# A change to a kernel

A Trainium2 kernel in raw Bass. Each change is traced through the code before it is run; then its result is given, and at the end why.

## The inputs

From the reference program:

~~~python
kernel_name = 'mk_audio_tower_d1_tok_audfeat1024_r4_1b0c00'
~~~

The reference program's inputs, by name, type and shape:

~~~text
x: float32 [16, 375, 256]
L0_tok_W: float32 [256, 768]
L0_tok_b: float32 [256]
L0_attn_Wi: float32 [768, 256]
L0_attn_conv_w: float32 [384, 1, 4]
L0_attn_conv_b: float32 [384]
L0_attn_Wg: float32 [768, 384]
L0_attn_bg: float32 [768]
L0_attn_forget_base: float32 [384]
L0_attn_Wo: float32 [256, 384]
L0_ffn_w1: float32 [1024, 256]
L0_ffn_b1: float32 [1024]
L0_ffn_w2: float32 [256, 1024]
L0_ffn_b2: float32 [256]
~~~

## The kernel

This version passes the check below. Parts that the changes do not touch are left out, as marked.

~~~python
from contextlib import ExitStack
import concourse.bass as bass
from concourse import mybir
ALU = mybir.AluOpType
ACT = mybir.ActivationFunctionType
F32 = mybir.dt.float32
F32R = mybir.dt.float32r
P = 128
NSEQ = 16
T_IN = 375
DIM = 256
SHIFTS = (0, 3, 6)
T = T_IN - SHIFTS[-1]
TP = T + 1
TT = 123
NT = T // TT
KX = DIM // P
HID = 384
KH = HID // P
FF = 1024
KF = FF // P
PART = ((0, 5), (5, 8))
LAST_PART = ((0, 3), (3, 6), (6, 8))
TAPS = 4
NJ = len(SHIFTS) * KX
LN_EPS = 1e-5
BETA_EPS = 1e-6
GATE_C = -8.0
S_CONVW, S_CONVB, S_BG, S_BASE, S_B1 = 0, 12, 15, 21, 24
S_COLS = 32
SP_STEPS = 20
BANK_FG = (7, 0, 1, 5, 6, 4)
BANK_T2 = (2, 3)
BANK_TOK = (7, 0, 1)
BANK_E = (5, 6, 4, 2, 3, 1, 5, 6)
BANK_T1 = (7, 0)
BANK_T1_FIRST = (5, 6)
BANK_E_NEXT_LAST = (7, 0, 1, 2, 3, 5, 6, 4)
BANK_ATT_LAST = (7, 0, 1)
BANK_T2_LAST = (7, 0)
BANK_FFN_LAST = (7, 0, 4)
BANK_U = (7, 0, 1)
BANK_GATE = (2, 3, 4)
BANK_ATT = (5, 6, 4)
BANK_FFN = 2
def need(eng, sem, value):
    if isinstance(value, int) and value <= 0:
        return
    eng.wait_ge(sem, value)
def parts(n):
    return LAST_PART if at(n, NSEQ - 1) else PART
def e_banks(n):
    return BANK_E_NEXT_LAST if at(n, NSEQ - 2) else BANK_E
def at(i, k):
    return isinstance(i, int) and i == k
def tower(nc, xT, wtokT, wiT, wgT, woT, w1T, w2T, params, rows, out):
    with ExitStack() as ctx:
        def sb(name, shape, dt=F32):
            return ctx.enter_context(nc.sbuf_tensor(name, shape, dt))
        def sem(name):
            return ctx.enter_context(nc.semaphore(name))
        ps = ctx.enter_context(nc.psum_tensor("ps", [P, 8, 512], F32))
        tok_wh, tok_wl = sb("tok_wh", [P, NJ, DIM], F32R), sb("tok_wl", [P, NJ, DIM], F32R)
        wi_h, wi_l = sb("wi_h", [P, KX, 2 * HID], F32R), sb("wi_l", [P, KX, 2 * HID], F32R)
        wg_h, wg_l = sb("wg_h", [P, KH, 2 * HID], F32R), sb("wg_l", [P, KH, 2 * HID], F32R)
# ... lines 66 to 69 left out
        par = sb("par", [P, S_COLS])
        row = sb("row", [P, 2, DIM])
        alpha1 = sb("alpha1", [P, KF])
        alpha2 = sb("alpha2", [P, DIM])
# ... lines 74 to 85 left out
        ffn_s = sb("ffn_s", [P, NT, DIM])
        xn1, xn2 = sb("xn1", [P, NT, DIM]), sb("xn2", [P, NT, DIM])
# ... lines 88 to 94 left out
        uc = sb("uc", [P, KH, T])
# ... lines 96 to 100 left out
        beta = sb("beta", [P, KH, T])
        state = sb("state", [P, KH, T])
        y_h, y_l = sb("y_h", [P, KH, T], F32R), sb("y_l", [P, KH, T], F32R)
        g = sb("g", [P, KF, T])
        stage_c = g[:, :, :].rearrange("p a b -> p (a b)")[:, 0:KH * 2 * HID]
# ... lines 106 to 110 left out
        out_stored = [sem("out_stored0"), sem("out_stored1")]
        consts_ready, ident_zero, ident_ready, pads_ready = (
            sem("consts_ready"), sem("ident_zero"), sem("ident_ready"), sem("pads_ready"))
        w_hi, w_lo = sem("w_hi"), sem("w_lo")
        sp_step, sp_exp = sem("sp_step"), sem("sp_exp")
        sign_part, signs_ready = sem("sign_part"), sem("signs_ready")
        folded = sem("folded")
        abs_ready, alpha_sum, alpha_ready = sem("abs_ready"), sem("alpha_sum"), sem("alpha_ready")
        x_hi, x_split = sem("x_hi"), sem("x_split")
        tok_done, h_ready = sem("tok_done"), sem("h_ready")
# ... lines 121 to 123 left out
        xn1_ready, t1_done, xa_hi, xa_lo = sem("xn1_ready"), sem("t1_done"), sem("xa_hi"), sem("xa_lo")
        gi_done = sem("gi_done")
        tap0_ready, taps, u_hi, u_lo = sem("tap0_ready"), sem("taps"), sem("u_hi"), sem("u_lo")
        gate_ready = sem("gate_ready")
        fg_done, tanh_ready = sem("fg_done"), sem("tanh_ready")
        decay_ready, sq_ready, ln_ready, beta_ready = (
            sem("decay_ready"), sem("sq_ready"), sem("ln_ready"), sem("beta_ready"))
        v_ready, xt_ready, scanned, y_ready, y_hi, y_lo = (
            sem("v_ready"), sem("xt_ready"), sem("scanned"), sem("y_ready"), sem("y_hi"), sem("y_lo"))
        att_done, h2_ready = sem("att_done"), sem("h2_ready")
        xn2_ready, t2_done, xb_hi, xb_lo = sem("xn2_ready"), sem("t2_done"), sem("xb_hi"), sem("xb_lo")
        ff1_done, g_ready, g_hi, g_lo = sem("ff1_done"), sem("g_ready"), sem("g_hi"), sem("g_lo")
        ffn_done, ffn_scaled, outb_ready, out_ready = (
            sem("ffn_done"), sem("ffn_scaled"), sem("outb_ready"), sem("out_ready"))
        def raw(a):
            return a.bitcast(F32)
        def steps(eng, body):
# ... lines 141 to 144 left out
                body(2 * pair + 1, 1)
            for i in (NSEQ - 2, NSEQ - 1):
                body(i, i % 2)
        def exists(i):
            return not isinstance(i, int) or 0 <= i < NSEQ
        block = ctx.enter_context(nc.Block())
        @block.sync
        def _(sp_eng):
            def load(n, p):
                need(sp_eng, x_split, n - 1)
                sp_eng.dma_start(x_raw[:, p], xT[n]).then_inc(in_x[p], 16)
            def store(n, p):
                need(sp_eng, out_ready, n + 1)
                sp_eng.dma_start(out[n], outb[0:TT, p]).then_inc(out_stored[p], 16)
            def store_tiles(n, p):
                for t in range(NT):
# ... lines 161 to 163 left out
            for k in (0, 1):
                cols = slice(k * NJ // 2 * DIM, (k + 1) * NJ // 2 * DIM)
                sp_eng.dma_start(stage_a[:, cols], wtokT[:, cols]).then_inc(in_tok[k], 16)
            sp_eng.dma_start(stage_b[:, 0:KX * 2 * HID], wiT).then_inc(in_wi, 16)
            load(1, 1)
            sp_eng.dma_start(stage_c[:, :], wgT).then_inc(in_wg, 16)
            sp_eng.wait_ge(w_hi, 2)
            sp_eng.wait_ge(w_lo, 2)
            sp_eng.dma_start(stage_a[:, :], w1T).then_inc(in_w1, 16)
            sp_eng.wait_ge(w_hi, 4)
            sp_eng.wait_ge(w_lo, 3 + KH)
            sp_eng.dma_start(stage_c[:, 0:KH * DIM], woT).then_inc(in_wo, 16)
            sp_eng.dma_start(stage_b[:, :], w2T).then_inc(in_w2, 16)
            def body(i, p):
                if exists(i + 2):
                    load(i + 2, p)
                if exists(i - 1):
                    store(i - 1, 1 - p)
            steps(sp_eng, body)
            store_tiles(NSEQ - 1, (NSEQ - 1) % 2)
            sp_eng.wait_ge(out_stored[0], 16 * (NSEQ // 2))
            sp_eng.wait_ge(out_stored[1], 16 * (NSEQ // 2 - 1 + NT))
        @block.gpsimd
        def _(pool):
# ... lines 188 to 197 left out
            def split_x(n, p):
                pool.wait_ge(x_hi, n + 1)
                hi, lo = (x1_h, x1_l) if at(n, 1) else (x_h[:, :, :], x_l[:, :, :])
                pool.tensor_tensor(lo, x_raw[:, p], raw(hi), ALU.subtract).then_inc(x_split, 1)
            def rsqrt(n, which):
                pool.wait_ge(veps_ready[which], n + 1)
                pool.tensor_tensor(rstd[which][0:TT, :], var_eps[which][0:TT, :], mhalf[0:TT, :],
                                   ALU.pow).then_inc(rstd_ready[which], 1)
# ... lines 206 to 223 left out
            def body(i, p):
                if at(i, 1):
                    residual(0, 0)
                if exists(i + 1) and not at(i, 0):
                    rsqrt(i + 1, 0)
                if at(i, 1):
                    fold(1, stage_b, DIM)
                if exists(i + 2):
                    split_x(i + 2, p)
                if at(i, 0):
                    fold(0, stage_a, FF)
                else:
                    residual(i, p)
                if exists(i - 1):
                    finish(i - 1, 1 - p)
            def finish(n, p):
                pool.wait_ge(outb_ready, n + 1)
                pool.wait_ge(ffn_scaled, n + 1)
                pool.tensor_tensor(outb[0:TT, p], outb[0:TT, p], ffn_s[0:TT], ALU.add).then_inc(out_ready, 1)
            split_x(0, 0)
            split_x(1, 1)
            rsqrt(0, 0)
            rsqrt(1, 0)
            pool.wait_ge(tok_done, 6)
            for padded in (u_h, u_l):
                pool.memset(raw(padded[:, :, T:TP]), 0.0).then_inc(pads_ready, 1)
            pool.wait_ge(in_row, 16)
            steps(pool, body)
        @block.scalar
        def _(act):
            act.dma_start(par[:, :], params).then_inc(in_par, 16)
            act.dma_start(row[:, :, :], rows.partition_broadcast(P)).then_inc(in_row, 16)
            act.wait_ge(sp_step, 2)
            act.activation(sp[:, 2], sp[:, 1], ACT.Exp, scale=-1.0).then_inc(sp_exp, 1)
            def hi_part(dst, src, arrived):
                act.wait_ge(arrived, 16)
                act.activation(dst, src, ACT.Copy).then_inc(w_hi, 1)
            def magnitudes(k, stage):
                act.wait_ge(signs_ready, k + 1)
                act.activation(stage[:, :], stage[:, :], ACT.Abs).then_inc(abs_ready, 1)
            def x_part(n, p):
                act.wait_ge(in_x[p], 8 * (n - p) + 16)
                if not at(n, 1):
                    need(act, tok_done, 3 * n)
                dst = x1_h if at(n, 1) else x_h[:, :, :]
                act.activation(dst, x_raw[:, p], ACT.Copy).then_inc(x_hi, 1)
# ... lines 270 to 276 left out
            def xa_parts(n, banks):
                for c in range(KX):
                    act.wait_ge(t1_done, 2 * n + c + 1)
                    if c == 0:
                        need(act, gi_done, 6 * n)
                    act.activation(xa_h[:, c, 0:T], ps[:, banks[c], 0:T], ACT.Copy).then_inc(xa_hi, 1)
            def last_tap(n, chunks=range(KH)):
                for c in chunks:
                    act.wait_ge(gi_done, 6 * n + c + 1)
                    if c == 0:
                        need(act, v_ready, n)
                        need(act, u_lo, 3 * n)
                    act.activation(uc[:, c], ps[:, BANK_U[c], 0:T], ACT.Identity,
                                   scale=par[:, S_CONVW + TAPS * c + 3:S_CONVW + TAPS * c + 4],
                                   bias=par[:, S_CONVB + c:S_CONVB + c + 1]).then_inc(tap0_ready, 1)
            def gate_gelu(n, p):
                for c in range(KH):
                    act.wait_ge(gi_done, 6 * n + KH + c + 1)
                    if c == 0:
                        need(act, y_ready, n - 1)
                    act.activation(gate[:, p, c], ps[:, BANK_GATE[c], 0:T], ACT.Gelu).then_inc(gate_ready, 1)
            def u_parts(n):
                need(act, fg_done, 6 * n)
                for c in range(KH):
                    act.wait_ge(taps, 9 * n + 6 + c + 1)
                    act.activation(u_h[:, c, 0:T], uc[:, c], ACT.Copy).then_inc(u_hi, 1)
            def gates_tanh(n, ms=range(2 * KH)):
                for m in ms:
                    act.wait_ge(fg_done, 6 * n + m + 1)
                    if m == 0:
                        need(act, scanned, 3 * n)
                    if m == KH:
                        need(act, y_lo, n)
                    dst = decay[:, m] if m < KH else state[:, m - KH]
                    act.activation(dst, ps[:, BANK_FG[m], 0:T], ACT.Tanh, scale=0.5,
                                   bias=half_bg[:, m:m + 1]).then_inc(tanh_ready, 1)
            def xb_parts(n, banks=BANK_T2):
                for c in range(KX):
                    act.wait_ge(t2_done, 2 * n + c + 1)
                    if c == 0:
                        need(act, ff1_done, 8 * n)
                    act.activation(xb_h[:, c, 0:T], ps[:, banks[c], 0:T], ACT.Copy).then_inc(xb_hi, 1)
            def decays(n):
                act.preload_act_table_set("natural_log_exp_and_others")
                for c in range(KH):
                    if at(n, 0):
                        last_tap(1, [c])
                    act.wait_ge(tanh_ready, 6 * n + c + 1)
                    act.activation(decay[:, c], decay[:, c], ACT.Exp, scale=decay_c[:, c:c + 1],
                                   bias=decay_c[:, c:c + 1]).then_inc(decay_ready, 1)
                if at(n, NSEQ - 1):
                    xb_parts(n - 1)
                else:
                    act.wait_ge(decay_ready, 3 * n + 3)
                    need(act, xt_ready, n)
                    act.activation(beta[:, :, :], decay[:, :, :], ACT.Square).then_inc(sq_ready, 1)
                act.wait_ge(sq_ready, n + 1)
                act.activation(beta[:, :, :], beta[:, :, :], ACT.Ln, scale=-0.25,
                               bias=ln_bias[:, 0:1]).then_inc(ln_ready, 1)
                act.wait_ge(ln_ready, n + 1)
                act.activation(beta[:, :, :], beta[:, :, :], ACT.Exp, scale=0.5).then_inc(beta_ready, 1)
            def ffn_gelu(n, half, chunks=None):
                for c in chunks or range(*parts(n)[half]):
                    act.wait_ge(ff1_done, 8 * n + c + 1)
                    if c == parts(n)[half][0]:
                        need(act, g_lo, 2 * n if at(n, NSEQ - 1) else 2 * n - 1 + half)
                    act.activation(g[:, c], ps[:, e_banks(n)[c], 0:T], ACT.Gelu, scale=alpha1[:, c:c + 1],
                                   bias=par[:, S_B1 + c:S_B1 + c + 1]).then_inc(g_ready, 1)
            def ffn_hi(n, half):
                a, b = parts(n)[half]
                act.wait_ge(g_ready, 8 * n + b)
                need(act, ffn_done, n)
                act.activation(g_h[:, a:b], g[:, a:b],
                               ACT.Copy).then_inc(g_hi, 1)
            def y_part_chunk(n, c):
                act.wait_ge(y_ready, n + 1 + c)
                if c == 0:
                    act.wait_ge(att_done, 3 * n)
                act.activation(y_h[:, c], state[:, c], ACT.Copy).then_inc(y_hi, 1)
            def y_part(n):
                act.wait_ge(y_ready, n + 1)
                need(act, att_done, 3 * n)
                act.activation(y_h[:, :, :], state[:, :, :], ACT.Copy).then_inc(y_hi, 1)
            act.wait_ge(in_par, 16)
            xa_parts(0, BANK_T1_FIRST)
            last_tap(0)
            gate_gelu(0, 0)
            xa_parts(1, BANK_T1_FIRST)
            u_parts(0)
            hi_part(wo_h[:, :, :].rearrange("p a b -> p (a b)"), stage_c[:, 0:KH * DIM], in_wo)
            def first(i, p):
                gates_tanh(0)
                act.wait_ge(sp_step, SP_STEPS)
                decays(0)
                u_parts(1)
                gate_gelu(1, 1)
                y_part(0)
                x_part(2, 0)
                magnitudes(0, stage_a)
            def last(i, p):
                n = NSEQ - 1
                gates_tanh(n, range(KH))
                decays(n)
                gates_tanh(n, range(KH, 2 * KH))
                ffn_gelu(n - 1, 0, range(0, 3))
                y_part_chunk(n, 0)
                ffn_gelu(n - 1, 0, range(3, 4))
# ... lines 384 to 389 left out
            def body(i, p):
                if at(i, 0):
                    return first(i, p)
                if at(i, NSEQ - 1):
                    return last(i, p)
                gates_tanh(i)
                if at(i, 1):
                    magnitudes(1, stage_b)
                    decays(i)
                    xb_parts(i - 1)
                    act.wait_ge(w_lo, 4 + KH)
                    act.wait_ge(alpha_ready, 1)
                else:
                    xb_parts(i - 1)
                    decays(i)
                ffn_gelu(i - 1, 0, range(0, 4))
                xa_parts(i + 1, BANK_T1)
                ffn_gelu(i - 1, 0, range(4, 5))
                ffn_hi(i - 1, 0)
                ffn_gelu(i - 1, 1)
                y_part(i)
                last_tap(i + 1)
                ffn_hi(i - 1, 1)
                gate_gelu(i + 1, 1 - p)
                if exists(i + 2):
                    x_part(i + 2, p)
                u_parts(i + 1)
# ... lines 417 to 423 left out
        def _(dve):
# ... lines 425 to 456 left out
            def lo_part(k, dst, src, hi):
                dve.wait_ge(w_hi, k)
                dve.tensor_tensor(dst, src, raw(hi), ALU.subtract).then_inc(w_lo, 1)
            def flat(a):
                return a[:, :, :].rearrange("p a b -> p (a b)")
# ... lines 462 to 465 left out
            def signs(k, dst, stage, arrived):
                dve.wait_ge(arrived, 16)
                dve.tensor_scalar(dst, stage, 0.0, None, ALU.is_lt).then_inc(sign_part, 1)
                dve.wait_ge(sign_part, k)
                dve.scalar_tensor_tensor(out=dst, in0=stage, scalar=0.0, in1=raw(dst), op0=ALU.is_gt,
                                         op1=ALU.subtract).then_inc(signs_ready, 1)
            def add_tok(n, p):
                for t in range(NT):
                    dve.wait_ge(tok_done, 3 * n + t + 1)
                    if t == 0:
                        need(dve, outb_ready, n - 1)
                    dve.tensor_tensor(h[0:TT, p, t], ps[0:TT, BANK_TOK[t], 0:DIM], row[0:TT, 0],
                                      ALU.add).then_inc(h_ready, 1)
                    dve.wait_ge(h_ready, 3 * n + t + 1)
                    dve.bn_stats(stats[0][0:TT, t], h[0:TT, p, t]).then_inc(bn_ready[0], 1)
            def moments(n, which):
                st, mo = stats[which][0:TT], moment[which]
                dve.wait_ge(bn_ready[which], 3 * n + 3)
                dve.tensor_tensor(mo[0:TT, :, 0:2], st[:, :, 1:3], st[:, :, 4:6], ALU.add).then_inc(sums_ready[which], 1)
                dve.tensor_tensor(mo[0:TT, :, 2], st[:, :, 1], st[:, :, 4], ALU.subtract).then_inc(sums_ready[which], 1)
                dve.wait_ge(sums_ready[which], 2 * n + 2)
                dve.tensor_scalar(mo[0:TT, :, 3], mo[0:TT, :, 1], 1.0 / DIM, LN_EPS, ALU.mult,
                                  ALU.add).then_inc(terms_ready[which], 1)
                dve.scalar_tensor_tensor(out=mo[0:TT, :, 4], in0=mo[0:TT, :, 2], scalar=0.25, in1=mo[0:TT, :, 2],
                                         op0=ALU.mult, op1=ALU.mult).then_inc(terms_ready[which], 1)
                dve.tensor_scalar(mean[which][0:TT, :], mo[0:TT, :, 0], 0.5, None, ALU.mult).then_inc(
                    terms_ready[which], 1)
                dve.wait_ge(terms_ready[which], 3 * n + 3)
                dve.tensor_tensor(var_eps[which][0:TT, :], mo[0:TT, :, 3], mo[0:TT, :, 4], ALU.add).then_inc(
                    veps_ready[which], 1)
            def norm(n, p, which, xn, ready, transposed):
                dve.wait_ge(rstd_ready[which], n + 1)
                need(dve, transposed, 2 * n)
                for t in range(NT):
                    dve.tensor_scalar(xn[0:TT, t], h[0:TT, p, t], mean[which][0:TT, t:t + 1],
                                      rstd[which][0:TT, t:t + 1], ALU.subtract, ALU.mult).then_inc(ready, 1)
            def xa_low(n, banks):
                for c in range(KX):
                    dve.wait_ge(xa_hi, 2 * n + c + 1)
                    dve.tensor_tensor(xa_l[:, c, 0:T], ps[:, banks[c], 0:T], raw(xa_h[:, c, 0:T]),
                                      ALU.subtract).then_inc(xa_lo, 1)
            def conv(n, delays):
                for d in delays:
                    for c in range(KH):
                        if d == 1:
                            dve.wait_ge(tap0_ready, 3 * n + c + 1)
                        else:
                            dve.wait_ge(taps, 9 * n + 3 * (d - 2) + c + 1)
                        w = S_CONVW + TAPS * c + 3 - d
                        dve.scalar_tensor_tensor(out=uc[:, c, d:T], in0=ps[:, BANK_U[c], 0:T - d],
                                                 scalar=par[:, w:w + 1], in1=uc[:, c, d:T],
                                                 op0=ALU.mult, op1=ALU.add).then_inc(taps, 1)
            def u_low(n):
                for c in range(KH):
                    dve.wait_ge(u_hi, 3 * n + c + 1)
                    dve.tensor_tensor(u_l[:, c, 0:T], uc[:, c], raw(u_h[:, c, 0:T]), ALU.subtract).then_inc(u_lo, 1)
            def input_term(n):
                dve.wait_ge(tanh_ready, 6 * n + 6)
                dve.scalar_tensor_tensor(out=state[:, :, :], in0=state[:, :, :], scalar=1.0, in1=uc[:, :, :],
                                         op0=ALU.add, op1=ALU.mult).then_inc(v_ready, 1)
            def xb_low(n, banks=BANK_T2):
                for c in range(KX):
                    dve.wait_ge(xb_hi, 2 * n + c + 1)
                    dve.tensor_tensor(xb_l[:, c, 0:T], ps[:, banks[c], 0:T], raw(xb_h[:, c, 0:T]),
                                      ALU.subtract).then_inc(xb_lo, 1)
            def scale_input(n):
                dve.wait_ge(v_ready, n + 1)
                dve.wait_ge(beta_ready, n + 1)
                dve.tensor_tensor(state[:, :, :], state[:, :, :], beta[:, :, :], ALU.mult).then_inc(xt_ready, 1)
            def recur(n):
                dve.wait_ge(xt_ready, n + 1)
                for c in range(KH):
                    dve.tensor_tensor_scan(state[:, c], decay[:, c], state[:, c], 0.0, ALU.mult,
                                           ALU.add).then_inc(scanned, 1)
            def gated(n, p):
                dve.wait_ge(scanned, 3 * n + 3)
                dve.wait_ge(gate_ready, 3 * n + 3)
                dve.tensor_tensor(state[:, :, :], state[:, :, :], gate[:, p], ALU.mult).then_inc(y_ready, 1)
            def y_low(n):
                dve.wait_ge(y_hi, n + 1)
                dve.tensor_tensor(y_l[:, :, :], state[:, :, :], raw(y_h[:, :, :]), ALU.subtract).then_inc(y_lo, 1)
            def ffn_low(n, half):
                a, b = parts(n)[half]
                dve.wait_ge(g_hi, 2 * n + half + 1)
                dve.tensor_tensor(g_l[:, a:b], g[:, a:b], raw(g_h[:, a:b]), ALU.subtract).then_inc(g_lo, 1)
            def add_att(n, p):
                banks = BANK_ATT_LAST if at(n, NSEQ - 1) else BANK_ATT
                for t in range(NT):
                    dve.wait_ge(att_done, 3 * n + t + 1)
                    dve.tensor_tensor(h[0:TT, p, t], h[0:TT, p, t], ps[0:TT, banks[t], 0:DIM],
                                      ALU.add).then_inc(h2_ready, 1)
                for t in range(NT):
                    dve.wait_ge(h2_ready, 3 * n + t + 1)
                    dve.bn_stats(stats[1][0:TT, t], h[0:TT, p, t]).then_inc(bn_ready[1], 1)
                moments(n, 1)
            def scale_ffn(n):
                dve.wait_ge(ffn_done, n + 1)
                need(dve, out_ready, n)
                prod = ps[0:TT, BANK_FFN:BANK_FFN + 2].rearrange("p b n -> p (b n)")
                for t in range(NT):
                    ins = dve.tensor_tensor(ffn_s[0:TT, t], prod[:, t * DIM:(t + 1) * DIM], alpha2[0:TT, :],
                                            ALU.mult)
                ins.then_inc(ffn_scaled, 1)
            def wg_low(k):
                cols = slice(k * 2 * HID, (k + 1) * 2 * HID)
                lo_part(4, wg_l[:, k], stage_c[:, cols], wg_h[:, k])
            dve.wait_ge(in_row, 16)
            add_tok(0, 0)
            moments(0, 0)
            norm(0, 0, 0, xn1, xn1_ready, t1_done)
            add_tok(1, 1)
            wg_low(0)
            xa_low(0, BANK_T1_FIRST)
            moments(1, 0)
            wg_low(1)
            norm(1, 1, 0, xn1, xn1_ready, t1_done)
            wg_low(2)
            conv(0, (1, 2, 3))
            u_low(0)
            xa_low(1, BANK_T1_FIRST)
            softplus()
            lo_part(5, flat(wo_l), stage_c[:, 0:KH * DIM], flat(wo_h))
            def first(i, p):
                signs(1, flat(w1_sign), stage_a[:, :], in_w1)
                input_term(0)
                conv(1, (1, 2, 3))
                scale_input(0)
                u_low(1)
                recur(0)
                gated(0, 0)
                y_low(0)
                signs(2, flat(w2_sign), stage_b[:, :], in_w2)
            def last(i, p):
# ... lines 599 to 622 left out
                def low_chunk(c):
                    dve.wait_ge(y_hi, n + 1 + c)
                    dve.tensor_tensor(y_l[:, c], state[:, c], raw(y_h[:, c]), ALU.subtract).then_inc(y_lo, 1)
# ... lines 626 to 638 left out
                low_chunk(1)
                low_chunk(2)
                ffn_low(n - 1, 0)
                ffn_low(n - 1, 1)
                add_att(n, p)
                norm(n, p, 1, xn2, xn2_ready, t2_done)
                scale_ffn(n - 1)
            def body(i, p):
                if at(i, 0):
                    return first(i, p)
                if at(i, NSEQ - 1):
                    return last(i, p)
                input_term(i)
                if at(i, 1):
                    add_att(0, 0)
                    norm(0, 0, 1, xn2, xn2_ready, t2_done)
                    dve.wait_ge(alpha_sum, 1)
                    dve.tensor_scalar(alpha1[:, :], ps[:, BANK_ATT[2], 0:2 * KF:2], 1.0 / DIM, None,
                                      ALU.mult).then_inc(alpha_ready, 1)
                xb_low(i - 1)
                add_tok(i + 1, 1 - p)
                moments(i + 1, 0)
                scale_input(i)
                norm(i + 1, 1 - p, 0, xn1, xn1_ready, t1_done)
                recur(i)
                xa_low(i + 1, BANK_T1)
                gated(i, p)
                ffn_low(i - 1, 0)
                y_low(i)
                conv(i + 1, (1,))
                ffn_low(i - 1, 1)
                conv(i + 1, (2, 3))
                u_low(i + 1)
                if at(i, 1):
                    dve.wait_ge(alpha_sum, 2)
                    dve.tensor_scalar(alpha2[:, :], ps[:, BANK_FFN + 1, 0:DIM], 1.0 / FF, None,
                                      ALU.mult).then_inc(alpha_ready, 1)
                add_att(i, p)
                norm(i, p, 1, xn2, xn2_ready, t2_done)
                scale_ffn(i - 1)
            steps(dve, body)
# ... lines 680 to 685 left out
            dve.wait_ge(out_ready, n)
            for t in range(NT):
                dve.wait_ge(ffn_done, n + 1 + t)
                dve.tensor_tensor(ffn_s[0:TT, t], ps[0:TT, BANK_FFN_LAST[t], 0:DIM], alpha2[0:TT, :],
                                  ALU.mult).then_inc(ffn_scaled, 1)
                dve.wait_ge(ffn_scaled, n + 1 + t)
                dve.tensor_tensor(outb[0:TT, p, t], outb[0:TT, p, t], ffn_s[0:TT, t], ALU.add).then_inc(out_ready, 1)
        @block.tensor
        def _(pe):
            def split_product(acc, pairs, first=True, last=True):
                for k, (a, b) in enumerate(pairs):
                    ins = pe.matmul(acc, a, b, start=(first and k == 0), stop=(last and k == len(pairs) - 1))
                return ins
            def A(n):
                pe.wait_ge(x_split, n + 1)
                xs = (x1_h, x1_l) if at(n, 1) else (x_h, x_l)
                for t in range(NT):
                    if at(n, 1):
                        pe.wait_ge(h_ready, t + 1)
                    else:
                        need(pe, tanh_ready, 6 * (n - 1) + t + 1)
                    for j in range(NJ):
                        if at(n, 0) and t == 0 and j % (NJ // 2) == 0:
                            pe.wait_ge(w_lo, 1 + 2 * j // NJ)
                        f0 = t * TT + SHIFTS[j // KX]
                        xh, xl = (x[:, j % KX, f0:f0 + TT] for x in xs)
                        ins = split_product(ps[0:TT, BANK_TOK[t], 0:DIM],
                                            [(xh, tok_wh[:, j]), (xh, tok_wl[:, j]), (xl, tok_wh[:, j])],
                                            j == 0, j == NJ - 1)
                    ins.then_inc(tok_done, 1)
            def transposes(n, xn, ready, banks, done):
                for t in range(NT):
                    pe.wait_ge(ready, 3 * n + t + 1)
                    for c in range(KX):
                        ins = pe.transpose(ps[:, banks[c], t * TT:(t + 1) * TT], xn[0:TT, t, c * P:(c + 1) * P],
                                           ident[0:TT, 0:TT])
                        if t == NT - 1:
                            ins.then_inc(done, 1)
            def B(n, prev):
                for m in range(2 * KH):
                    held = {2: 5, 3: 3, 4: 4, 5: 2}
                    if exists(prev) and m in held:
                        pe.wait_ge(g_ready, 8 * prev + held[m] + 1)
                    if at(n, 0) and m < KH:
                        pe.wait_ge(h_ready, NT + m + 1)
                    if at(n, 1) and m in (0, 1, 2, 5):
                        pe.wait_ge(tanh_ready, m + 1)
                    bank = BANK_U[m] if m < KH else BANK_GATE[m - KH]
                    f0 = HID + m * P if m < KH else (m - KH) * P
                    for k in range(KX):
                        wh, wl = wi_h[:, k, f0:f0 + P], wi_l[:, k, f0:f0 + P]
                        if m == 0:
                            pe.wait_ge(xa_lo, 2 * n + k + 1)
                        ins = split_product(ps[:, bank, 0:TP], [(wh, xa_h[:, k]), (wl, xa_h[:, k]), (wh, xa_l[:, k])],
                                            k == 0, k == KX - 1)
                    ins.then_inc(gi_done, 1)
            def C(n, ms=range(2 * KH)):
                for m in ms:
                    if at(n, 1):
                        if m == 2 * KH - 1:
                            pe.wait_ge(gate_ready, 6)
                    elif m >= KH:
                        need(pe, h2_ready, 3 * (n - 1) + (m - KH) + 1)
                    if at(n, 0) and m == KH:
                        pe.wait_ge(xa_lo, 4)
                    for k in range(KH):
                        wh, wl = wg_h[:, k, m * P:(m + 1) * P], wg_l[:, k, m * P:(m + 1) * P]
                        if m == 0:
                            pe.wait_ge(u_lo, 3 * n + k + 1)
                        ins = split_product(ps[:, BANK_FG[m], 0:TP], [(wh, u_h[:, k]), (wl, u_h[:, k]), (wh, u_l[:, k])],
                                            k == 0, k == KH - 1)
                    ins.then_inc(fg_done, 1)
            def D(n, prev):
                banks = BANK_ATT_LAST if at(n, NSEQ - 1) else BANK_ATT
                for t in range(NT):
                    if at(n, 0):
                        pe.wait_ge(tanh_ready, 6 + KH + t + 1)
                    elif at(n, NSEQ - 1):
                        pe.wait_ge(g_ready, 8 * prev + t + 1)
                    elif t < 2:
                        pe.wait_ge(g_ready, 8 * prev + 7 + t)
                    else:
                        pe.wait_ge(gate_ready, 3 * (n + 1) + 3)
                    for k in range(KH):
                        if t == 0 and (k == 0 or at(n, NSEQ - 1)):
                            pe.wait_ge(y_lo, n + 1 + k)
                        yh, yl = (y[:, k, t * TT:(t + 1) * TT] for y in (y_h, y_l))
                        ins = split_product(ps[0:TT, banks[t], 0:DIM],
                                            [(yh, wo_h[:, k]), (yh, wo_l[:, k]), (yl, wo_h[:, k])],
                                            k == 0, k == KH - 1)
                    ins.then_inc(att_done, 1)
            def E(n, half):
                for c in range(*parts(n)[half]):
                    if at(n, 0) and c == 2:
                        pe.wait_ge(alpha_ready, 1)
                    if at(n, NSEQ - 2):
                        held = {0: 1, 1: 2, 2: 3, 5: 4, 6: 5, 7: 6}
                        if c in held:
                            pe.wait_ge(tanh_ready, 6 * (n + 1) + held[c])
                    elif c < 3 and exists(n + 1):
                        pe.wait_ge(tanh_ready, 6 * (n + 1) + 4 + c)
                    if at(n, NSEQ - 1) and c == 3:
                        pe.wait_ge(ffn_scaled, n)
                    if c >= 6 and not at(n, NSEQ - 2):
                        pe.wait_ge(g_ready, 8 * n + c - 5)
                    for k in range(KX):
                        if c == 0:
                            pe.wait_ge(xb_lo, 2 * n + k + 1)
                        w = w1_sign[:, k, c * P:(c + 1) * P]
                        ins = split_product(ps[:, e_banks(n)[c], 0:TP], [(w, xb_h[:, k]), (w, xb_l[:, k])],
                                            k == 0, k == KX - 1)
                    ins.then_inc(ff1_done, 1)
            def ffn_pairs(t, a, b):
                return [(gp[:, c, t * TT:(t + 1) * TT], w2_sign[:, c]) for c in range(a, b) for gp in (g_h, g_l)]
            def F(n):
                if exists(n + 2):
                    pe.wait_ge(gate_ready, 3 * (n + 2) + 2)
                if at(n, 0):
                    pe.wait_ge(alpha_ready, 2)
                prod = ps[0:TT, BANK_FFN:BANK_FFN + 2].rearrange("p b n -> p (b n)")
                for t in range(NT):
                    for k, (a, b) in enumerate(parts(n)):
                        if t == 0:
                            pe.wait_ge(g_lo, 2 * n + k + 1)
                        ins = split_product(prod[:, t * DIM:(t + 1) * DIM], ffn_pairs(t, a, b), a == 0, b == KF)
                ins.then_inc(ffn_done, 1)
            def F_last(n):
                for k, (a, b) in enumerate(parts(n)):
                    pe.wait_ge(g_lo, 2 * n + k + 1)
                    for t in range(NT):
                        ins = split_product(ps[0:TT, BANK_FFN_LAST[t], 0:DIM], ffn_pairs(t, a, b), a == 0, b == KF)
                        if b == KF:
                            ins.then_inc(ffn_done, 1)
            A(0)
            A(1)
            pe.wait_ge(ident_ready, 1)
            transposes(0, xn1, xn1_ready, BANK_T1_FIRST, t1_done)
            pe.wait_ge(w_lo, 3)
            pe.wait_ge(pads_ready, 4)
            B(0, -1)
            transposes(1, xn1, xn1_ready, BANK_T1_FIRST, t1_done)
            pe.wait_ge(w_lo, 3 + KH)
            pe.wait_ge(pads_ready, 6)
            def body(i, p):
                if at(i, 0):
                    C(0)
                    B(1, -1)
                    return
                if at(i, NSEQ - 1):
                    C(i, range(KH))
                    pe.wait_ge(ffn_scaled, i - 1)
                    transposes(i - 1, xn2, xn2_ready, BANK_T2, t2_done)
                    C(i, range(KH, 2 * KH))
                    E(i - 1, 0)
                    E(i - 1, 1)
                    D(i, i - 1)
                    F(i - 1)
                    return
                C(i)
                if at(i, 1):
                    pe.wait_ge(w_lo, 4 + KH)
                    D(0, -1)
                    A(2)
                    pe.wait_ge(consts_ready, 3)
                    pe.wait_ge(folded, 1)
                    pe.wait_ge(h2_ready, 3)
                    for c in range(KF):
                        ins = pe.matmul(ps[:, BANK_ATT[2], 2 * c:2 * c + 2], stage_a[:, c * P:(c + 1) * P],
                                        ones[:, 0:2], start=True, stop=True)
                    ins.then_inc(alpha_sum, 1)
                    transposes(0, xn2, xn2_ready, BANK_T2, t2_done)
                else:
                    pe.wait_ge(ffn_scaled, i - 1)
                    transposes(i - 1, xn2, xn2_ready, BANK_T2, t2_done)
                    A(i + 1)
                E(i - 1, 0)
                transposes(i + 1, xn1, xn1_ready, BANK_T1, t1_done)
                E(i - 1, 1)
                B(i + 1, i - 1)
                if at(i, 1):
                    pe.wait_ge(folded, 4)
                    pe.wait_ge(gate_ready, 3 * (i + 1) + 2)
                    pe.matmul(ps[:, BANK_FFN + 1, 0:DIM], ones[:, :], stage_b[:, 0:DIM], start=True,
                              stop=True).then_inc(alpha_sum, 1)
                D(i, i - 1)
                F(i - 1)
# ... lines 872 to 880 left out
def kernel(x, L0_tok_W, L0_tok_b, L0_attn_Wi, L0_attn_conv_w, L0_attn_conv_b, L0_attn_Wg, L0_attn_bg,
# ... lines 882 to 885 left out
    def cols(v):
        return np.asarray(v).reshape(-1, P).T
# ... lines 888 to 901 left out
    args = [nc.dram_tensor(name, a.shape, F32, kind="ExternalInput").ap() for name, a in arrays.items()]
    out = nc.dram_tensor("out", (NSEQ, T, DIM), F32, kind="ExternalOutput").ap()
# ... lines 904 to 907 left out
~~~

## The check

Each version is built for the chip and then run in the instruction-level simulator with its race detector on. The run must end, and the outputs must be finite and agree with the reference within bounds. A version can fail by a data race, a semaphore race, a deadlock, NaN or inf, wrong values, a read of memory that it has not written, or a refusal by the build. The simulator fills memory that was never written with NaN and refuses most reads of bytes that still belong to an earlier tile.

## Change 1, to the kernel above

~~~diff
--- before.py
+++ after.py
@@ -35,10 +35,12 @@
 BANK_E = (5, 6, 4, 2, 3, 1, 5, 6)
 BANK_T1 = (7, 0)
 BANK_T1_FIRST = (5, 6)
+BANK_T1_SECOND = (2, 3)
 BANK_E_NEXT_LAST = (7, 0, 1, 2, 3, 5, 6, 4)
 BANK_ATT_LAST = (7, 0, 1)
 BANK_T2_LAST = (7, 0)
-BANK_FFN_LAST = (7, 0, 4)
+BANK_E_LAST = (6, 4, 1, 2, 3, 5, 6, 4)
+BANK_FFN_LAST = {-2: (2, 3, 5), -1: (7, 0, 1)}
 BANK_U = (7, 0, 1)
 BANK_GATE = (2, 3, 4)
 BANK_ATT = (5, 6, 4)
@@ -50,7 +52,7 @@
 def parts(n):
     return LAST_PART if at(n, NSEQ - 1) else PART
 def e_banks(n):
-    return BANK_E_NEXT_LAST if at(n, NSEQ - 2) else BANK_E
+    return BANK_E_NEXT_LAST if at(n, NSEQ - 2) else BANK_E_LAST if at(n, NSEQ - 1) else BANK_E
 def at(i, k):
     return isinstance(i, int) and i == k
 def tower(nc, xT, wtokT, wiT, wgT, woT, w1T, w2T, params, rows, out):
@@ -111,7 +113,7 @@
         out_stored = [sem("out_stored0"), sem("out_stored1")]
         consts_ready, ident_zero, ident_ready, pads_ready = (
             sem("consts_ready"), sem("ident_zero"), sem("ident_ready"), sem("pads_ready"))
-        w_hi, w_lo = sem("w_hi"), sem("w_lo")
+        w_hi, w_lo, wg_lo = sem("w_hi"), sem("w_lo"), sem("wg_lo")
         sp_step, sp_exp = sem("sp_step"), sem("sp_exp")
         sign_part, signs_ready = sem("sign_part"), sem("signs_ready")
         folded = sem("folded")
@@ -145,6 +147,10 @@
                 body(2 * pair + 1, 1)
             for i in (NSEQ - 2, NSEQ - 1):
                 body(i, i % 2)
+        def ffn_tile(n, t):
+            if at(n, NSEQ - 2) or at(n, NSEQ - 1):
+                return ps[0:TT, BANK_FFN_LAST[n - NSEQ][t], 0:DIM]
+            return ps[0:TT, BANK_FFN:BANK_FFN + 2].rearrange("p b n -> p (b n)")[:, t * DIM:(t + 1) * DIM]
         def exists(i):
             return not isinstance(i, int) or 0 <= i < NSEQ
         block = ctx.enter_context(nc.Block())
@@ -171,7 +177,8 @@
             sp_eng.wait_ge(w_lo, 2)
             sp_eng.dma_start(stage_a[:, :], w1T).then_inc(in_w1, 16)
             sp_eng.wait_ge(w_hi, 4)
-            sp_eng.wait_ge(w_lo, 3 + KH)
+            sp_eng.wait_ge(w_lo, 3)
+            sp_eng.wait_ge(wg_lo, KH)
             sp_eng.dma_start(stage_c[:, 0:KH * DIM], woT).then_inc(in_wo, 16)
             sp_eng.dma_start(stage_b[:, :], w2T).then_inc(in_w2, 16)
             def body(i, p):
@@ -240,13 +247,20 @@
                 pool.wait_ge(outb_ready, n + 1)
                 pool.wait_ge(ffn_scaled, n + 1)
                 pool.tensor_tensor(outb[0:TT, p], outb[0:TT, p], ffn_s[0:TT], ALU.add).then_inc(out_ready, 1)
+            def wg_low(k):
+                pool.wait_ge(w_hi, 4)
+                pool.tensor_tensor(wg_l[:, k], stage_c[:, k * 2 * HID:(k + 1) * 2 * HID], raw(wg_h[:, k]),
+                                   ALU.subtract).then_inc(wg_lo, 1)
             split_x(0, 0)
             split_x(1, 1)
+            wg_low(0)
             rsqrt(0, 0)
-            rsqrt(1, 0)
+            wg_low(1)
+            wg_low(2)
             pool.wait_ge(tok_done, 6)
             for padded in (u_h, u_l):
                 pool.memset(raw(padded[:, :, T:TP]), 0.0).then_inc(pads_ready, 1)
+            rsqrt(1, 0)
             pool.wait_ge(in_row, 16)
             steps(pool, body)
         @block.scalar
@@ -298,7 +312,7 @@
             def u_parts(n):
                 need(act, fg_done, 6 * n)
                 for c in range(KH):
-                    act.wait_ge(taps, 9 * n + 6 + c + 1)
+                    act.wait_ge(taps, 9 * n + 3 * (c + 1) if at(n, 0) or at(n, 1) else 9 * n + 6 + c + 1)
                     act.activation(u_h[:, c, 0:T], uc[:, c], ACT.Copy).then_inc(u_hi, 1)
             def gates_tanh(n, ms=range(2 * KH)):
                 for m in ms:
@@ -324,6 +338,8 @@
                     act.wait_ge(tanh_ready, 6 * n + c + 1)
                     act.activation(decay[:, c], decay[:, c], ACT.Exp, scale=decay_c[:, c:c + 1],
                                    bias=decay_c[:, c:c + 1]).then_inc(decay_ready, 1)
+                if at(n, 0):
+                    u_parts(1)
                 if at(n, NSEQ - 1):
                     xb_parts(n - 1)
                 else:
@@ -361,14 +377,14 @@
             xa_parts(0, BANK_T1_FIRST)
             last_tap(0)
             gate_gelu(0, 0)
-            xa_parts(1, BANK_T1_FIRST)
             u_parts(0)
             hi_part(wo_h[:, :, :].rearrange("p a b -> p (a b)"), stage_c[:, 0:KH * DIM], in_wo)
             def first(i, p):
-                gates_tanh(0)
+                gates_tanh(0, range(KH))
+                xa_parts(1, BANK_T1_SECOND)
+                gates_tanh(0, range(KH, 2 * KH))
                 act.wait_ge(sp_step, SP_STEPS)
                 decays(0)
-                u_parts(1)
                 gate_gelu(1, 1)
                 y_part(0)
                 x_part(2, 0)
@@ -377,6 +393,7 @@
                 n = NSEQ - 1
                 gates_tanh(n, range(KH))
                 decays(n)
+                act.preload_act_table_set("gelu_and_others")
                 gates_tanh(n, range(KH, 2 * KH))
                 ffn_gelu(n - 1, 0, range(0, 3))
                 y_part_chunk(n, 0)
@@ -397,7 +414,7 @@
                     magnitudes(1, stage_b)
                     decays(i)
                     xb_parts(i - 1)
-                    act.wait_ge(w_lo, 4 + KH)
+                    act.wait_ge(w_lo, 4)
                     act.wait_ge(alpha_ready, 1)
                 else:
                     xb_parts(i - 1)
@@ -405,8 +422,9 @@
                 ffn_gelu(i - 1, 0, range(0, 4))
                 xa_parts(i + 1, BANK_T1)
                 ffn_gelu(i - 1, 0, range(4, 5))
+                ffn_gelu(i - 1, 1, range(5, 6))
                 ffn_hi(i - 1, 0)
-                ffn_gelu(i - 1, 1)
+                ffn_gelu(i - 1, 1, range(6, 8))
                 y_part(i)
                 last_tap(i + 1)
                 ffn_hi(i - 1, 1)
@@ -511,10 +529,20 @@
                             dve.wait_ge(tap0_ready, 3 * n + c + 1)
                         else:
                             dve.wait_ge(taps, 9 * n + 3 * (d - 2) + c + 1)
-                        w = S_CONVW + TAPS * c + 3 - d
-                        dve.scalar_tensor_tensor(out=uc[:, c, d:T], in0=ps[:, BANK_U[c], 0:T - d],
-                                                 scalar=par[:, w:w + 1], in1=uc[:, c, d:T],
-                                                 op0=ALU.mult, op1=ALU.add).then_inc(taps, 1)
+                        tap(c, d)
+            def tap(c, d):
+                w = S_CONVW + TAPS * c + 3 - d
+                dve.scalar_tensor_tensor(out=uc[:, c, d:T], in0=ps[:, BANK_U[c], 0:T - d],
+                                         scalar=par[:, w:w + 1], in1=uc[:, c, d:T],
+                                         op0=ALU.mult, op1=ALU.add).then_inc(taps, 1)
+            def conv_by_chunk(n):
+                for c in range(KH):
+                    for d in range(1, TAPS):
+                        if d == 1:
+                            dve.wait_ge(tap0_ready, 3 * n + c + 1)
+                        else:
+                            dve.wait_ge(taps, 9 * n + 3 * c + d - 1)
+                        tap(c, d)
             def u_low(n):
                 for c in range(KH):
                     dve.wait_ge(u_hi, 3 * n + c + 1)
@@ -528,10 +556,13 @@
                     dve.wait_ge(xb_hi, 2 * n + c + 1)
                     dve.tensor_tensor(xb_l[:, c, 0:T], ps[:, banks[c], 0:T], raw(xb_h[:, c, 0:T]),
                                       ALU.subtract).then_inc(xb_lo, 1)
-            def scale_input(n):
-                dve.wait_ge(v_ready, n + 1)
-                dve.wait_ge(beta_ready, n + 1)
-                dve.tensor_tensor(state[:, :, :], state[:, :, :], beta[:, :, :], ALU.mult).then_inc(xt_ready, 1)
+            def scale_input(n, a=0, b=KH):
+                if a == 0:
+                    dve.wait_ge(v_ready, n + 1)
+                    dve.wait_ge(beta_ready, n + 1)
+                ins = dve.tensor_tensor(state[:, a:b], state[:, a:b], beta[:, a:b], ALU.mult)
+                if b == KH:
+                    ins.then_inc(xt_ready, 1)
             def recur(n):
                 dve.wait_ge(xt_ready, n + 1)
                 for c in range(KH):
@@ -561,36 +592,28 @@
             def scale_ffn(n):
                 dve.wait_ge(ffn_done, n + 1)
                 need(dve, out_ready, n)
-                prod = ps[0:TT, BANK_FFN:BANK_FFN + 2].rearrange("p b n -> p (b n)")
-                for t in range(NT):
-                    ins = dve.tensor_tensor(ffn_s[0:TT, t], prod[:, t * DIM:(t + 1) * DIM], alpha2[0:TT, :],
-                                            ALU.mult)
+                for t in range(NT):
+                    ins = dve.tensor_tensor(ffn_s[0:TT, t], ffn_tile(n, t), alpha2[0:TT, :], ALU.mult)
                 ins.then_inc(ffn_scaled, 1)
-            def wg_low(k):
-                cols = slice(k * 2 * HID, (k + 1) * 2 * HID)
-                lo_part(4, wg_l[:, k], stage_c[:, cols], wg_h[:, k])
             dve.wait_ge(in_row, 16)
             add_tok(0, 0)
             moments(0, 0)
             norm(0, 0, 0, xn1, xn1_ready, t1_done)
             add_tok(1, 1)
-            wg_low(0)
             xa_low(0, BANK_T1_FIRST)
             moments(1, 0)
-            wg_low(1)
+            conv_by_chunk(0)
+            u_low(0)
             norm(1, 1, 0, xn1, xn1_ready, t1_done)
-            wg_low(2)
-            conv(0, (1, 2, 3))
-            u_low(0)
-            xa_low(1, BANK_T1_FIRST)
             softplus()
             lo_part(5, flat(wo_l), stage_c[:, 0:KH * DIM], flat(wo_h))
             def first(i, p):
+                xa_low(1, BANK_T1_SECOND)
                 signs(1, flat(w1_sign), stage_a[:, :], in_w1)
                 input_term(0)
-                conv(1, (1, 2, 3))
+                conv_by_chunk(1)
+                u_low(1)
                 scale_input(0)
-                u_low(1)
                 recur(0)
                 gated(0, 0)
                 y_low(0)
@@ -639,8 +662,8 @@
                 low_chunk(1)
                 low_chunk(2)
                 ffn_low(n - 1, 0)
+                add_att(n, p)
                 ffn_low(n - 1, 1)
-                add_att(n, p)
                 norm(n, p, 1, xn2, xn2_ready, t2_done)
                 scale_ffn(n - 1)
             def body(i, p):
@@ -652,14 +675,18 @@
                 if at(i, 1):
                     add_att(0, 0)
                     norm(0, 0, 1, xn2, xn2_ready, t2_done)
+                    add_tok(2, 0)
+                    xb_low(0)
                     dve.wait_ge(alpha_sum, 1)
                     dve.tensor_scalar(alpha1[:, :], ps[:, BANK_ATT[2], 0:2 * KF:2], 1.0 / DIM, None,
                                       ALU.mult).then_inc(alpha_ready, 1)
-                xb_low(i - 1)
-                add_tok(i + 1, 1 - p)
+                else:
+                    xb_low(i - 1)
+                    add_tok(i + 1, 1 - p)
                 moments(i + 1, 0)
-                scale_input(i)
+                scale_input(i, 0, 2)
                 norm(i + 1, 1 - p, 0, xn1, xn1_ready, t1_done)
+                scale_input(i, 2, 3)
                 recur(i)
                 xa_low(i + 1, BANK_T1)
                 gated(i, p)
@@ -668,11 +695,11 @@
                 conv(i + 1, (1,))
                 ffn_low(i - 1, 1)
                 conv(i + 1, (2, 3))
-                u_low(i + 1)
                 if at(i, 1):
                     dve.wait_ge(alpha_sum, 2)
                     dve.tensor_scalar(alpha2[:, :], ps[:, BANK_FFN + 1, 0:DIM], 1.0 / FF, None,
                                       ALU.mult).then_inc(alpha_ready, 1)
+                u_low(i + 1)
                 add_att(i, p)
                 norm(i, p, 1, xn2, xn2_ready, t2_done)
                 scale_ffn(i - 1)
@@ -686,7 +713,7 @@
             dve.wait_ge(out_ready, n)
             for t in range(NT):
                 dve.wait_ge(ffn_done, n + 1 + t)
-                dve.tensor_tensor(ffn_s[0:TT, t], ps[0:TT, BANK_FFN_LAST[t], 0:DIM], alpha2[0:TT, :],
+                dve.tensor_tensor(ffn_s[0:TT, t], ffn_tile(n, t), alpha2[0:TT, :],
                                   ALU.mult).then_inc(ffn_scaled, 1)
                 dve.wait_ge(ffn_scaled, n + 1 + t)
                 dve.tensor_tensor(outb[0:TT, p, t], outb[0:TT, p, t], ffn_s[0:TT, t], ALU.add).then_inc(out_ready, 1)
@@ -744,10 +771,10 @@
                     if at(n, 1):
                         if m == 2 * KH - 1:
                             pe.wait_ge(gate_ready, 6)
-                    elif m >= KH:
+                    elif m >= KH and not at(n, 0):
                         need(pe, h2_ready, 3 * (n - 1) + (m - KH) + 1)
                     if at(n, 0) and m == KH:
-                        pe.wait_ge(xa_lo, 4)
+                        pe.wait_ge(xa_lo, 2)
                     for k in range(KH):
                         wh, wl = wg_h[:, k, m * P:(m + 1) * P], wg_l[:, k, m * P:(m + 1) * P]
                         if m == 0:
@@ -802,19 +829,20 @@
                     pe.wait_ge(gate_ready, 3 * (n + 2) + 2)
                 if at(n, 0):
                     pe.wait_ge(alpha_ready, 2)
-                prod = ps[0:TT, BANK_FFN:BANK_FFN + 2].rearrange("p b n -> p (b n)")
                 for t in range(NT):
                     for k, (a, b) in enumerate(parts(n)):
                         if t == 0:
                             pe.wait_ge(g_lo, 2 * n + k + 1)
-                        ins = split_product(prod[:, t * DIM:(t + 1) * DIM], ffn_pairs(t, a, b), a == 0, b == KF)
+                        ins = split_product(ffn_tile(n, t), ffn_pairs(t, a, b), a == 0, b == KF)
                 ins.then_inc(ffn_done, 1)
             def F_last(n):
                 for k, (a, b) in enumerate(parts(n)):
                     pe.wait_ge(g_lo, 2 * n + k + 1)
                     for t in range(NT):
-                        ins = split_product(ps[0:TT, BANK_FFN_LAST[t], 0:DIM], ffn_pairs(t, a, b), a == 0, b == KF)
-                        if b == KF:
+                        if at(n, NSEQ - 2) and k == 0 and t == 2:
+                            pe.wait_ge(g_ready, 8 * n + 6)
+                        ins = split_product(ffn_tile(n, t), ffn_pairs(t, a, b), a == 0, b == KF)
+                        if b == KF and (t == NT - 1 or at(n, NSEQ - 1)):
                             ins.then_inc(ffn_done, 1)
             A(0)
             A(1)
@@ -823,12 +851,14 @@
             pe.wait_ge(w_lo, 3)
             pe.wait_ge(pads_ready, 4)
             B(0, -1)
-            transposes(1, xn1, xn1_ready, BANK_T1_FIRST, t1_done)
-            pe.wait_ge(w_lo, 3 + KH)
+            pe.wait_ge(wg_lo, KH)
             pe.wait_ge(pads_ready, 6)
             def body(i, p):
                 if at(i, 0):
-                    C(0)
+                    C(0, range(KH))
+                    pe.wait_ge(gate_ready, 2)
+                    transposes(1, xn1, xn1_ready, BANK_T1_SECOND, t1_done)
+                    C(0, range(KH, 2 * KH))
                     B(1, -1)
                     return
                 if at(i, NSEQ - 1):
@@ -839,13 +869,14 @@
                     E(i - 1, 0)
                     E(i - 1, 1)
                     D(i, i - 1)
-                    F(i - 1)
+                    F_last(i - 1)
                     return
                 C(i)
                 if at(i, 1):
-                    pe.wait_ge(w_lo, 4 + KH)
+                    pe.wait_ge(w_lo, 4)
                     D(0, -1)
                     A(2)
+                    transposes(0, xn2, xn2_ready, BANK_T2, t2_done)
                     pe.wait_ge(consts_ready, 3)
                     pe.wait_ge(folded, 1)
                     pe.wait_ge(h2_ready, 3)
@@ -853,7 +884,6 @@
                         ins = pe.matmul(ps[:, BANK_ATT[2], 2 * c:2 * c + 2], stage_a[:, c * P:(c + 1) * P],
                                         ones[:, 0:2], start=True, stop=True)
                     ins.then_inc(alpha_sum, 1)
-                    transposes(0, xn2, xn2_ready, BANK_T2, t2_done)
                 else:
                     pe.wait_ge(ffn_scaled, i - 1)
                     transposes(i - 1, xn2, xn2_ready, BANK_T2, t2_done)
~~~

### Trace

1. The diff in order.
- New `BANK_T1_SECOND` (2,3), `BANK_E_LAST`, and `BANK_FFN_LAST` as a dict; `e_banks` picks `BANK_E_LAST` at sequence 15.
- New semaphore `wg_lo`; `ffn_tile` picks the FFN accumulators.
- SP waits `w_lo` 3 and `wg_lo` 3 before loading wo.
- `wg_low` moves from DVE to Pool; `rsqrt(1, 0)` moves behind the pads.
- `u_parts` thresholds change for n = 0, 1; `u_parts(1)` moves into `decays(0)`; `xa_parts(1)` moves between the tanh halves; a gelu table preload is added in `last`.
- `ffn_gelu` chunk 5 is pulled ahead of `ffn_hi(i-1, 0)`.
- DVE gets `conv_by_chunk`, a split `scale_input`, `ffn_tile` reads, and reordered start, `first`, `last` and body.
- PE: `C(0)` waits `xa_lo` 2; `F_last` serves 14 too; `transposes(1)` moves into the middle of `C(0)`; `transposes(0, xn2)` precedes the alpha1 matmuls.

2. `wg_l` on Pool. It waits `w_hi` 4; wo is the fifth hi part (`lo_part(5, ...)`), so the first four precede `xa_parts(0)`, in lines left out. Does `wg_low(0)` ahead of `rsqrt(0, 0)` make a cycle? The wg DMA on SP waits nothing on Pool (`load(1, 1)` needs `x_split` 0), so none is visible. All operands are in SBUF, which GpSimd may use. PE reads `wg_l` after `pe.wait_ge(wg_lo, KH)`. `stage_c` is refilled after `wg_lo` 3, closing the read-before-overwrite.

3. `w_lo` counts. Formerly 3 + 3 + 1 = 7; now 3 + 1 = 4. ACT and PE wait 4, SP waits 3. `stage_c` aliases `g`: the first gelu write follows `act.wait_ge(w_lo, 4)`, which follows `w_hi` 5, `in_wo`, and SP's wait on `wg_lo`. Ordered.

4. `rsqrt(1, 0)` after the pads: Pool first waits `tok_done` 6, which is A(1); A(1) needs `h_ready` 1..3 from `add_tok(0)` only. `norm(1)` is DVE's next consumer, after `u_low(0)`. B(0) needs `pads_ready` 4 and C(0) needs 6, both incremented before `rsqrt(1)`. No loop.

5. `conv_by_chunk`. For n=0: c=0 d=2 waits taps 1, d=3 waits 2; c=1 d=2 waits 3+2-1=4; c=2 d=3 waits 8. `u_parts(0)` waits 3, 6, 9, exactly each chunk's last tap. For n=1 the base is 9: 12, 15, 18. n=2 uses `conv` with the old thresholds, base 18. They match.

6. C(0) banks are (7,0,1 | 5,6,4). Banks 7, 0, 1 held U: `u_lo` 1 is incremented after DVE finished all of `conv_by_chunk(0)`. Banks 5, 6 held T1_FIRST: `xa_lo` 2 says both low parts of sequence 0 were taken. Bank 4 held gate chunk 2. The new code waits only `gate_ready` 2, and the old `xa_lo` 4 had implied all three gelus, so is bank 4 free at m=5? C(0) m=0 waits `u_lo` 1, which follows `u_hi` 1 from `u_parts(0)`, issued on ACT after all of `gate_gelu(0, 0)`. The Trainium skill's tensor engine page gives ACT as strict FIFO, and the PSUM page says an engine-attached increment fires on completion; so gelu chunk 2 has read bank 4.

7. `transposes(1)` into banks 2, 3: `gate_ready` 2 frees both. `xa_parts(1)` waits `t1_done` 3, 4 and `gi_done` 6, so `xa_h` is no longer read by B(0). B(1) m=3, 4 writes banks 2, 3 after m=0 waited `xa_lo` 3, 4. `norm(1)` overwrites `xn1` after `t1_done` 2.

8. Cycle at i=0. ACT: tanh 0..2, `xa_parts(1)`, tanh 3..5, `decays(0)`. PE: C 0..2, transposes, C 3..5, B(1). DVE: `norm(1)`, softplus, `lo_part(5)`, `xa_low(1)`, signs, `input_term(0)` (tanh 6), `conv_by_chunk(1)`, `u_low(1)`, `scale_input(0)`. `lo_part(5)` needs ACT's `hi_part(wo)`, which precedes the tanhs. `last_tap(1)` needs `v_ready` 1, before conv on DVE. `u_parts(1)` needs taps 12.. and `fg_done` 6; beta comes after it, and `u_low(1)` needs no beta. The chain is acyclic. `softplus` internals are left out.

9. i=1. DVE: `add_att(0)`, `norm`, `add_tok(2)`, `xb_low(0)`, then `alpha_sum` 1. PE: D(0), A(2), `transposes(0, xn2)`, alpha. `add_tok(2)` needs `outb_ready` 1 from `residual(0, 0)`, first on Pool in that body; its waits are left out. `xb_low(0)` needs ACT's `xb_parts(0)`, which precedes ACT's wait on `alpha_ready` 1. Banks 2, 3 are free since C(1) m=5 waited `gate_ready` 6. Bank 4 keeps `h2_ready` 3. No circle shows.

10. `u_low(2)` after alpha2: `alpha_sum` 2 needs `gate_ready` 8 and folds; `gate_gelu(2)` precedes `u_parts(2)` on ACT and does not need `u_low(2)`.

11. Split `scale_input`. The 0:2 piece has no increment; `recur` waits `xt_ready` from the 2:3 piece. VectorE's queue is strict FIFO per the skill, and the wait covers the later piece, whose completion follows the earlier. The intervening `norm` touches neither `state` nor `beta`. ACT rewrites `beta` only after `xt_ready`.

12. Chunk 5 early. The guard is `c == parts(n)[half][0]`, 5 == 5, needing `g_lo` 2n, i.e. the earlier low half is done. PE issues c=5 without needing `ffn_hi(·, 0)`. E c=6 waits `g_ready` 8n+1. `ffn_hi(0)` waits 8n+5, already met. Middle trip i=8, n=7: g_lo 14, ff1_done 62; consistent.

13. The tail. F_last(14) uses (2,3,5). `BANK_E_NEXT_LAST` put chunks 3, 4, 5 there; `g_lo` 29 covers 0..4 and `g_ready` 8·14+6 = 118 covers chunk 5. One increment gives `ffn_done` 15, and `scale_ffn(14)` waits 15. For 15 the increments give 16..18, matching `n + 1 + t`. The three groups lie in three banks, so none clears another's bits.

14. E(15) uses (6,4,1,2,3,5,6,4). Banks 6, 4: `xb_lo` 31 follows DVE's `ffn_low(14, 1)`, hence gelus 6 and 7. Bank 1: D(15) t=2, read by `add_att(15)` before the norm that feeds xb. Banks 2, 3, 5: `ffn_scaled` 15 at c=3. c=6 waits `g_ready` 121 and c=7 waits 122, the readers of chunks 0 and 1. F_last(15) uses 7, 0, 1: xb was read there, and chunk 2 is covered by `g_lo` 31. The last PE and DVE calls are left out.

15. `add_att(15)` before `ffn_low(14, 1)`: D(15) waits `g_ready` 113..115 and `y_lo`, not `g_lo` 30. No cycle. The preload of `gelu_and_others` before Tanh: the skill says a back-end pass puts a load before every activation that needs one, but does not list Tanh in that set; nothing printed turns this into a wrong value.

16. Weighing: no printed fault remains. The riskiest new access is C(0) m=5 into bank 4 with only `gate_ready` 2 awaited; it is closed by `pe.wait_ge(u_lo, 3 * n + k + 1)` through `u_parts(0)` behind `gate_gelu(0, 0)`. The forecast is a pass, with residual doubt over the left-out `residual` and `last` lines.

Verdict before the run: it passes the check (chance of passing: 85 in 100).

### Result

The version failed with a data race.

~~~text
RaceCondition: Single-core race (core 0)
WRITE(h) without proper synchronization with prior op READ(h) which is DVE instruction #107, but this WRITE is only synchronized with DVE instructions through #106.
Prior Instruction I-1164 : DVE TensorScalarPtr wait:S[rstd2]>=1 out=[dt.float32@xn2_set:[[768, 123], [1, 256]]] in=[dt.float32@h_set:[[1536, 123], [1, 256]], dt.float32@mean1_set:[[3, 123], [1, 1]], dt.float32@rstd1_set:[[3, 123], [1, 1]]] op0=AluOpType.subtract reverse0=False op1=AluOpType.mult reverse1=False apply_transpose=False is_tensor_scalar_addr=False is_scalar_tensor_tensor=False is_tensor_tensor_scan=False negate_second_output=False  update:S[xn2_ready]++1
Current Instruction I-1169 : DVE TensorTensor wait:S[outb_ready]>=1 out=[dt.float32@h_set:[[1536, 123], [1, 256]]] in=[dt.float32@ps_set+3584:[[4096, 123], [1, 256]], dt.float32@row_set:[[512, 123], [1, 256]]] op=AluOpType.add  update:S[h_ready]++1
~~~

## Trying a fix

The message pairs I-1164, DVE's first `xn2` write in `norm(0, 0, 1, ...)`, which reads `h` in slot 0, with I-1169, the first write of `add_tok(2, 0)` into the same bytes. I-1164 is DVE #107; I-1169 is ordered only after DVE #106. Its printed wait, `outb_ready` 1, is the residual's, not the norm's. Formerly `xb_low(0)` stood between them: its `xb_hi` wait follows `t2_done`, hence the transposes, hence `xn2_ready` 3. The change put `add_tok(2, 0)` ahead of `xb_low(0)` and lost that order, since DVE program order alone is not completion. A repair can await the three norm instructions. Waiting on `xn2_ready` keeps the new order, which swapping back would undo. The `else` branch still has `xb_low(i - 1)` first.

~~~diff
--- before.py
+++ after.py
@@ -676,4 +676,5 @@
                     add_att(0, 0)
                     norm(0, 0, 1, xn2, xn2_ready, t2_done)
+                    dve.wait_ge(xn2_ready, 3)
                     add_tok(2, 0)
                     xb_low(0)
~~~

`norm(0, 0, 1, ...)` raises `xn2_ready` once per tile, so 3 means that all three reads of `h` in slot 0 have completed before `add_tok(2, 0)` writes. DVE issued those increments itself, ahead of the wait, so no cycle arises, and the next increment, for sequence 1, comes after it. The remaining risk is a second race or a wrong order in the later moves, chiefly around left-out lines of the last trip. Chance of passing: 84 in 100.

The patched version passed the check.

The pass confirms that waiting for `xn2_ready` 3 cures the race on `h`, and shows no second fault; the patched version was not run on a chip. That `outb_ready` comes from the residual rests on left-out lines. The wait also orders tile 0 of `add_tok(2, 0)` after the last two norm tiles, which the reported race does not need; by the printed lines a wait for t + 1 before each tile would suffice, but that was not run. Moving `xb_low(0)` ahead would also restore the order, but undo that move.

## Why change 1 failed

The race detector's rule decides: a write of `h` must be synchronized with a prior read of the same bytes, even when both run on DVE. Before the change that protection was indirect: `xb_low(i - 1)` waited on a chain through ACT and PE that began at the norm's own completions. The `else` branch still has it.

Chip harm is unclear and not run. The Trainium skill's PSUM page gives VectorE a strict FIFO queue, and its VectorE page measures stale same-engine reads after writes, removed by one intervening operation. The pair here is a write after a read with two norm instructions between, so damage looks unlikely, but that is an inference; what the runs show is that the wait supplies the order that the detector asks for.

The trace in hindsight. Step 9 went wrong. It listed "`add_att(0)`, `norm`, `add_tok(2)`, `xb_low(0)`" and tested the new order for cycles and PSUM banks only. It never asked what SBUF `add_tok(2, 0)` overwrites, and so took neighbours on one DVE queue as ordered.

The printed code shows the overlap: both calls pass p=0 and name `h[0:TT, p, t]`, one as input and the other as output. Comparing with the removed lines shows which call's waits had kept them apart.

Step 9 did note that `add_tok(2)` needs `outb_ready` 1, but did not ask whether that could cover the norm reads; the message shows that it does not. Step 16's "no printed fault remains" is false for the same reason.

The counts in steps 5, 10, 13 and 14 recount correctly, and the patched version leaves them as they were.

To carry over. On ACT, DVE or Pool, when a call moves ahead of another on the same engine, list the buffers it reads and overwrites, and for each earlier access that conflicts with them find a wait, direct or through other engines, or an explicit drain, that covers its completion; here the overtaken call's semaphore chain was the only such cover for the reported read.
